# A change to a kernel

A Trainium2 kernel in Tile for eight cores. Each change is traced through the code before it is run; then its result is given, and at the end why.

## The inputs

From the reference program:

~~~python
kernel_name = 'mk_perceiver_d1_seqx_r4_1a2707'
~~~

The reference program's inputs, by name, type and shape, before any split over the cores:

~~~text
x: bfloat16 [4, 256, 256]
ctx_768: bfloat16 [4, 4096, 192]
L0_xattn_wq: bfloat16 [256, 256]
L0_xattn_bq: bfloat16 [256]
L0_xattn_wk: bfloat16 [256, 192]
L0_xattn_bk: bfloat16 [256]
L0_xattn_wv: bfloat16 [256, 192]
L0_xattn_bv: bfloat16 [256]
L0_xattn_wo: bfloat16 [256, 256]
L0_xattn_bo: bfloat16 [256]
L0_attn_w_qkv: bfloat16 [256, 768]
L0_attn_b_qkv: bfloat16 [768]
L0_attn_w_out: bfloat16 [256, 256]
L0_attn_b_out: bfloat16 [256]
L0_ffn_Wr: bfloat16 [256, 16]
L0_ffn_br: bfloat16 [16]
L0_ffn_W1: bfloat16 [16, 256, 1024]
L0_ffn_b1: bfloat16 [16, 1024]
L0_ffn_W2: bfloat16 [16, 1024, 256]
L0_ffn_b2: bfloat16 [16, 256]
~~~

## The kernel

This version passes the check below. Parts that the changes do not touch are left out, as marked.

~~~python
import numpy as np
import ml_dtypes
import concourse.bass as bass
import concourse.tile as tile
from concourse import mybir
BF = mybir.dt.bfloat16
F32 = mybir.dt.float32
AF = mybir.ActivationFunctionType
ALU = mybir.AluOpType
ALL = [list(range(8))]
EPS = 1e-5
SEL = 672
def input_shard_spec():
    b = ("core_a", "core_b")
    return {
        "x": (b, None, None),
        "ctx_768": (b, None, None),
        "L0_xattn_wq": ("hbm", None),
        "L0_xattn_bq": ("hbm",),
        "L0_xattn_wk": ("hbm", None),
        "L0_xattn_bk": ("hbm",),
# ... lines 22 to 32 stand in the diff
    c[:, 328:392] = np.abs(32 + q - key) <= 32
    return c
def _sels():
    out = np.zeros((2, 128, SEL), np.float32)
    for h in range(2):
        o = out[h]
        for s in range(160):
            half, d = (1 - h, s) if s < 32 else (h, s - 32)
            if s < 128:
                if d < 64:
                    o[half * 64 + d, s] = 1.0
                else:
                    o[half * 32 + d - 64, 128 + s] = 1.0
# ... lines 46 to 51 left out
        r = np.arange(64)
        o[r, 608 + (63 - r if h == 0 else r)] = 1.0
    return np.concatenate([out[0], out[1]], axis=1)
def kernel(tc, ins, outs):
    nc = tc.nc
    out = outs[0]
    v, act, pe, pool = nc.vector, nc.scalar, nc.tensor, nc.gpsimd
    bf = ml_dtypes.bfloat16
    cst_d = nc.inline_tensor(_consts().astype(bf), name="cst_d")
    sel_d = nc.inline_tensor(_sels().astype(bf), name="sel_d")
    g = lambda n: ins[n]
    from contextlib import ExitStack
    with ExitStack() as st:
        W = st.enter_context(tc.sbuf_pool(name="wp", bufs=1))
        S = st.enter_context(tc.sbuf_pool(name="sp", bufs=1))
        early = tc.sbuf_pool(name="early", bufs=1)
# ... lines 68 to 80 stand in the diff
        brow = W.tile([128, 128], BF, name="brow")
# ... lines 82 to 88 stand in the diff
        wr_b = W.tile([128, 2, 16], BF, name="wr_b")
        bo_b = W.tile([128, 256], BF, name="bo_b")
        bout_b = W.tile([64, 256], BF, name="bout_b")
        br_b = W.tile([64, 16], BF, name="br_b")
        b2n = W.tile([128, 256], BF, name="b2n")
        W1a = W.tile([128, 12, 2, 1024], BF, name="W1a")
        W2a = W.tile([128, 12, 8, 256], BF, name="W2a")
        pool.memset(brow[:], 0.0)
        pool.memset(b2n[:], 0.0)
        eps_t = W.tile([128, 1], F32, name="eps_t")
        v.memset(eps_t[:], EPS)
        nc.sync.dma_start(out=x_t[:], in_=g("x")[0].rearrange("(h p) d -> p h d", p=128))
        act.dma_start(out=cst[:], in_=cst_d[:, :])
        nc.sync.dma_start(out=wq_n[:], in_=g("L0_xattn_wq")[:, :])
        act.dma_start(out=brow[0:1, :], in_=g("L0_xattn_bq")[:].rearrange("(r p) -> r p", p=128))
        act.dma_start(out=brow[1:2, :], in_=g("L0_xattn_bk")[:].rearrange("(r p) -> r p", p=128))
        act.dma_start(out=brow[2:4, :], in_=g("L0_xattn_bv")[:].rearrange("(r p) -> r p", p=128))
        act.dma_start(out=brow[4:10, :], in_=g("L0_attn_b_qkv")[:].rearrange("(r p) -> r p", p=128))
        nc.sync.dma_start(out=wk_n[:], in_=g("L0_xattn_wk")[:, :])
# ... lines 108 to 114 stand in the diff
        nc.sync.dma_start(out=wr_b[:], in_=g("L0_ffn_Wr")[:, :].rearrange("(t p) d -> p t d", p=128))
        nc.sync.dma_start(out=b1n[:], in_=g("L0_ffn_b1")[:, :].rearrange("e (m p) -> (e m) p", p=128))
        nc.sync.dma_start(out=b2n[0:16, :], in_=g("L0_ffn_b2")[:, :])
        nc.sync.dma_start(out=bo_b[:], in_=g("L0_xattn_bo")[:].unsqueeze(0).to_broadcast([128, 256]))
        nc.sync.dma_start(out=bout_b[:], in_=g("L0_attn_b_out")[:].unsqueeze(0).to_broadcast([64, 256]))
        nc.sync.dma_start(out=br_b[:], in_=g("L0_ffn_br")[:].unsqueeze(0).to_broadcast([64, 16]))
        W1s = [W1a[:, e] for e in range(12)]
        W2s = [W2a[:, e] for e in range(12)]
        def load_expert(e):
            nc.sync.dma_start(out=W1s[e], in_=g("L0_ffn_W1")[e].rearrange("(k p) h -> p k h", p=128))
            nc.sync.dma_start(out=W2s[e], in_=g("L0_ffn_W2")[e].rearrange("(m p) d -> p m d", p=128))
        for e in range(12):
            load_expert(e)
# ... lines 128 to 141 stand in the diff
            act.activation(out=r[:], in_=r[:], func=AF.Exp, scale=-0.5)
            return r
        def layernorm(src, n, dst, name):
            bs = S.tile([n, 6], F32, name=name + "_bs")
            mv = S.tile([n, 2], F32, name=name + "_mv")
            v.bn_stats(out=bs[:], in_=src)
            v.bn_aggr(out=mv[:], in_=bs[:])
            r = rstd_of(mv[:, 1:2].unsqueeze(1), n, 1, name + "_r")
            for d in (dst if isinstance(dst, (list, tuple)) else [dst]):
                v.tensor_scalar(out=d, in0=src, scalar1=mv[:, 0:1], scalar2=r[:, 0, :], op0=ALU.subtract, op1=ALU.mult)
        xh = EP.tile([128, 2, 256], BF, name="xh")
        bs1 = S.tile([128, 2, 6], F32, name="bs1")
        mv1 = S.tile([128, 2, 2], F32, name="mv1")
# ... lines 155 to 158 left out
        for h in range(2):
            v.tensor_scalar(out=xh[:, h, :], in0=x_t[:, h, :], scalar1=mv1[:, h, 0:1], scalar2=r1[:, h, :],
                            op0=ALU.subtract, op1=ALU.mult)
        bT_ps = misc([128, 128], BF)
        pe.transpose(out=bT_ps[:], in_=brow[:], identity=ident)
        bT = W.tile([128, 16], F32, name="bT")
        v.tensor_copy(out=bT[:], in_=bT_ps[:, 0:16])
        bTb = W.tile([128, 16], BF, name="bTb")
        v.tensor_copy(out=bTb[:], in_=bT_ps[:, 0:16])
        wq_ps = misc([128, 2, 128], BF)
        for k in range(2):
            pe.transpose(out=wq_ps[:, k, :], in_=wq_n[:, k * 128:(k + 1) * 128], identity=ident)
        wqT = EP.tile([128, 2, 128], BF, name="wqT")
        v.tensor_copy(out=wqT[:], in_=wq_ps[:])
        wkv_ps = misc([96, 4, 128], BF)
        for i, w in enumerate((wk_n, wv_n)):
            for k in range(2):
                pe.transpose(out=wkv_ps[:, 2 * i + k, :], in_=w[:, k * 96:(k + 1) * 96], identity=ident)
        wkvT = EP.tile([96, 4, 128], BF, name="wkvT")
        v.tensor_copy(out=wkvT[:], in_=wkv_ps[:])
        xT_ps = misc([128, 2, 256])
        first = True
        for k in range(2):
            for h in range(2):
                perm = flip if h == 0 else ident
                for base, d0, n in ((0, 0, 64), (128, 64, 32), (192, 96, 32)):
                    pe.matmul(xT_ps[:, k, base + h * n:base + h * n + n], lhsT=xh[:, h, k * 128:(k + 1) * 128],
                              rhs=perm[:, d0:d0 + n], start=True, stop=True)
        xT = EP.tile([128, 2, 256], BF, name="xT")
        v.tensor_copy(out=xT[:], in_=xT_ps[:])
# ... lines 189 to 200 stand in the diff
            t_ps = misc([96, 2, 4, 128], BF)
            for c in range(2):
                for kk in range(4):
                    pe.transpose(out=t_ps[:, c, kk, :], in_=ctx_n[:, gi * 4 + kk, c * 96:(c + 1) * 96], identity=ident)
            cT = EP.tile([96, 2, 512], BF, name="cT", bufs=2)
            v.tensor_copy(out=cT[:], in_=t_ps[:].rearrange("p c k n -> p c (k n)"))
            yield
            k_ps = misc([128, 512])
            for c in range(2):
                pe.matmul(k_ps[:], lhsT=wkvT[:, c, :], rhs=cT[:, c, :], start=(c == 0), stop=(c == 1))
            v.tensor_scalar(out=KT[:, gi * 512:(gi + 1) * 512], in0=k_ps[:], scalar1=bT[:, 1:2], scalar2=None, op0=ALU.add)
            yield
            v_ps = misc([128, 4, 128])
            for kk in range(4):
                for c in range(2):
                    pe.matmul(v_ps[:, kk, :], lhsT=cT[:, c, kk * 128:(kk + 1) * 128], rhs=wkvT[:, 2 + c, :],
                              start=(c == 0), stop=(c == 1))
# ... lines 218 to 261 stand in the diff
                p()
        def chain(*gens):
            for ge in gens:
                yield from ge
        for gi in range(2):
            for _ in proj(gi):
                pass
        def proj_rest():
            for gi in range(2, 8):
# ... lines 271 to 288 stand in the diff
                r = S.tile([128, 8, 1], F32, name="rA")
                v.reciprocal(out=r[:], in_=accX[:, :, 16:17])
                v.tensor_tensor(out=dst.rearrange("p (i d) -> p i d", d=16), in0=accX[:, :, 0:16],
# ... lines 292 to 345 stand in the diff
        q2T = W.tile([128, 2, 160], F32, name="q2T")
        k2T = W.tile([128, 2, 160], BF, name="k2T")
        def make_oT_E():
            op = misc([128, 2, 128])
            own = W.tile([128, 2, 256], BF, name="ownE")
            v.tensor_copy(out=own[:], in_=oE_all[:, bass.ds(bat, 2), :])
            for s in range(2):
                pe.matmul(op[:, s, :], lhsT=own[:, s, 0:128], rhs=sel[:, 0:128], start=True, stop=False)
                pe.matmul(op[:, s, :], lhsT=own[:, s, 128:256], rhs=sel[:, 128:256], start=False, stop=True)
            v.tensor_copy(out=oT[:, :, 0:128], in_=op[:])
        def make_oT_C():
            op = misc([128, 2, 32])
            own = W.tile([64, 2, 128], BF, name="ownC")
            v.tensor_copy(out=own[:], in_=oC_all[:, bass.ds(bat, 2), :])
            for s in range(2):
                pe.matmul(op[:, s, :], lhsT=own[:, s, :], rhs=sel[0:64, 256:288], start=True, stop=True)
            v.tensor_copy(out=oT[:, :, 128:160], in_=op[:])
        def make_x1(c0, n, name):
            p = misc([n, 256])
            pe.matmul(p[:], lhsT=sel[:, 288 + c0:288 + c0 + n], rhs=x_t[:, 0, :], start=True, stop=False)
            pe.matmul(p[:], lhsT=sel[:, 448 + c0:448 + c0 + n], rhs=x_t[:, 1, :], start=False, stop=False)
            for s in range(2):
                pe.matmul(p[:], lhsT=oT[:, s, c0:c0 + n], rhs=woT[:, s, :], start=False, stop=(s == 1))
            x1 = W.tile([n, 256], F32, name=name)
            v.tensor_tensor(out=x1[:], in0=p[:], in1=xb[0:n, :], op=ALU.add)
            return x1
        def transpose_x(src, n, dst):
            tp = misc([128, 2, n], BF)
            for k in range(2):
                pe.transpose(out=tp[:, k, :], in_=src[:, k * 128:(k + 1) * 128], identity=ident[0:n, 0:n])
            v.tensor_copy(out=dst, in_=tp[:])
        def qk(c0, n):
            for t in range(2):
                p = misc([128, 2, n])
                for w in range(2):
                    for k in range(2):
                        pe.matmul(p[:, w, :], lhsT=wqkv[:, k, w * 256 + t * 128:w * 256 + t * 128 + 128],
                                  rhs=x2T[:, k, c0:c0 + n], start=(k == 0), stop=(k == 1))
                v.tensor_scalar(out=q2T[:, t, c0:c0 + n], in0=p[:, 0, :], scalar1=bT[:, 4 + t:5 + t], scalar2=None, op0=ALU.add)
                v.tensor_scalar(out=k2T[:, t, c0:c0 + n], in0=p[:, 1, :], scalar1=bT[:, 6 + t:7 + t], scalar2=None, op0=ALU.add)
        def self_attn(blk, q0, k0, nk, mask, x1q):
            vp = misc([nk, 256])
            for k in range(2):
                pe.matmul(vp[:], lhsT=x2T[:, k, k0:k0 + nk], rhs=wqkv[:, k, 512:768], start=(k == 0), stop=(k == 1))
            v.tensor_copy(out=V2[0:nk, blk, :, 0:16], in_=vp[:].rearrange("p (i d) -> p i d", d=16))
            Q2 = W.tile([128, 2, 8, 64], BF, name="Q2")
            for t in range(2):
                v.tensor_tensor(out=Q2[:, t], in0=q2T[:, t, q0:q0 + 64].unsqueeze(1).to_broadcast([128, 8, 64]),
                                in1=bd.unsqueeze(2).to_broadcast([128, 8, 64]), op=ALU.mult)
            ps = PS.tile([nk, 2, 512], F32, name="ps")
            e = S.tile([nk, 16, 64], BF, name="e2")
            acc2 = misc([128, 8, 34])
            for t in range(2):
                pe.matmul(ps[:, t, :], lhsT=k2T[:, t, k0:k0 + nk], rhs=Q2[:, t].rearrange("p i q -> p (i q)"), start=True, stop=True)
                et = e[:, 8 * t:8 * t + 8, :]
                act.activation(out=et.rearrange("p i q -> p (i q)"), in_=ps[:, t, :], func=AF.Exp)
                v.tensor_tensor(out=et, in0=et, in1=mask[0:nk, :].unsqueeze(1).to_broadcast([nk, 8, 64]), op=ALU.mult)
            for j in range(8):
                pe.matmul(acc2[:, j, :], lhsT=e[:, 2 * j:2 * j + 2, :].rearrange("p i q -> p (i q)"),
                          rhs=V2[0:nk, blk, 2 * j:2 * j + 2, :].rearrange("p i d -> p (i d)"), start=(j == 0), stop=True,
                          skip_group_check=True)
            r = S.tile([128, 8, 2], F32, name="r2")
            v.reciprocal(out=r[:], in_=acc2[:].rearrange("p j (i d) -> p j i d", d=17)[:, :, :, 16])
            o2 = S.tile([64, 8, 2, 16], BF, name="o2")
            for i in range(2):
                v.tensor_tensor(out=o2[:, :, i, :], in0=acc2[64 * i:64 * i + 64, :, 17 * i:17 * i + 16],
                                in1=r[64 * i:64 * i + 64, :, i:i + 1].to_broadcast([64, 8, 16]), op=ALU.mult)
            o2T = S.tile([128, 2, 64], BF, name="o2T")
            transpose_x(o2[:].rearrange("p j i d -> p (j i d)"), 64, o2T[:])
            p = misc([64, 256])
            for s in range(2):
                pe.matmul(p[:], lhsT=o2T[:, s, :], rhs=wout[:, s, :], start=(s == 0), stop=(s == 1))
            x2 = W.tile([64, 256], F32, name="x2_%d" % blk)
            v.tensor_tensor(out=x2[:], in0=x1q, in1=ab[:], op=ALU.add)
            v.tensor_tensor(out=x2[:], in0=p[:], in1=x2[:], op=ALU.add)
            return x2
# ... lines 422 to 478 stand in the diff
                                  start=(m == 0), stop=(m == 7))
                if blk == 0:
                    v.tensor_copy(out=C_T[:, :, e:e + 1], in_=yp[:, :, 64:65])
                Ge = G[:, e, :].unsqueeze(1).to_broadcast([128, 2, 64])
# ... lines 483 to 493 stand in the diff
                for c in range(2):
                    pe.transpose(out=cp[:, c, :], in_=cb[:, c, :], identity=ident)
                v.tensor_tensor(out=C_n[:], in0=cp[:].rearrange("p c d -> p (c d)"), in1=b2n[:], op=ALU.add)
# ... lines 497 to 503 stand in the diff
                pe.transpose(out=yt[:, c * 128:(c + 1) * 128], in_=ysum[:, c, :], identity=identf[:])
# ... lines 505 to 528 stand in the diff
~~~

## The check

Each version is built for the chip and then run in the instruction-level simulator with its race detector on. The run must end, and the outputs must be finite and agree with the reference within bounds. A version can fail by a data race, a semaphore race, a deadlock, NaN or inf, wrong values, a read of memory that it has not written, or a refusal by the build. The simulator fills memory that was never written with NaN and refuses most reads of bytes that still belong to an earlier tile. Tile gives a tile its slot at its first write; tiles of one tag take their slots in the order in which the code first writes them, while other ready work may be reordered; a deadlock over slots is found when the kernel is built.

## Change 1, to the kernel above

~~~diff
--- before.py
+++ after.py
@@ -22,11 +22,12 @@
         "L0_xattn_wv": ("hbm", None),
     }
 def _consts():
-    c = np.zeros((128, 648), np.float32)
+    c = np.zeros((128, 396), np.float32)
     p = np.arange(128)
     c[p, p] = 1.0
     c[p, 128 + 127 - p] = 1.0
     c[p, 256 + p // 16] = 0.25
+    c[p, 392 + (p // 16) % 4] = 0.25
     q = np.arange(64)
     key = np.arange(128)[:, None]
     c[:, 264:328] = np.where(key < 32, q + key + 1, np.abs(q - (key - 32))) <= 32
@@ -68,13 +69,13 @@
         EP = early.__enter__()
         PS = st.enter_context(tc.psum_pool(name="ps", bufs=2))
         PA = st.enter_context(tc.psum_pool(name="pa", bufs=1))
-        PM = st.enter_context(tc.psum_pool(name="pm", bufs=3))
+        PM = st.enter_context(tc.psum_pool(name="pm", bufs=2))
         pid = nc.partition_id()
         par = pid % 2
         def misc(shape, dt=F32):
             return PM.tile(shape, dt, name="misc", tag="misc")
         x_t = W.tile([128, 2, 256], BF, name="x_t")
-        cst = W.tile([128, 648], BF, name="cst")
+        cst = W.tile([128, 396], BF, name="cst")
         wq_n = EP.tile([128, 256], BF, name="wq_n")
         wk_n = EP.tile([128, 192], BF, name="wk_n")
         wv_n = EP.tile([128, 192], BF, name="wv_n")
@@ -82,7 +83,7 @@
         b1n = W.tile([128, 128], BF, name="b1n")
         ctx_n = EP.tile([128, 32, 192], BF, name="ctx_n")
         ctx_v = g("ctx_768")[0].rearrange("(p k) d -> p k d", k=32)
-        sel_all = EP.tile([128, 2 * SEL], BF, name="sel_all")
+        sel = W.tile([128, SEL], BF, name="sel")
         wo_n = W.tile([128, 2, 256], BF, name="wo_n")
         wqkv = W.tile([128, 2, 768], BF, name="wqkv")
         wout = W.tile([128, 2, 256], BF, name="wout")
@@ -108,7 +109,7 @@
         nc.sync.dma_start(out=wv_n[:], in_=g("L0_xattn_wv")[:, :])
         for c in range(8):
             nc.sync.dma_start(out=ctx_n[:, 4 * c:4 * c + 4, :], in_=ctx_v[:, 4 * c:4 * c + 4, :])
-        nc.sync.dma_start(out=sel_all[:], in_=sel_d[:, :])
+        nc.sync.dma_start(out=sel[:], in_=sel_d[:, bass.ds(par * SEL, SEL)])
         nc.sync.dma_start(out=wo_n[:], in_=g("L0_xattn_wo")[:, :].rearrange("(t p) d -> p t d", p=128))
         nc.sync.dma_start(out=wqkv[:], in_=g("L0_attn_w_qkv")[:, :].rearrange("(t p) d -> p t d", p=128))
         nc.sync.dma_start(out=wout[:], in_=g("L0_attn_w_out")[:, :].rearrange("(t p) d -> p t d", p=128))
@@ -128,14 +129,13 @@
         ident = cst[:, 0:128]
         flip = cst[:, 128:256]
         bd = cst[:, 256:264]
+        bd4 = cst[:, 392:396]
         maskE = cst[:, 264:328]
         maskL = cst[:, 328:392]
         V_t = EP.tile([128, 32, 8, 17], BF, name="V_t")
         pool.memset(V_t[:], 1.0)
         V2 = W.tile([128, 2, 16, 17], BF, name="V2")
         pool.memset(V2[:], 1.0)
-        oE_m = W.tile([128, 256], BF, name="oE_m")
-        pool.memset(oE_m[:], 0.0)
         def rstd_of(var, n, w, name):
             r = S.tile([n, w, 1], F32, name=name)
             act.activation(out=r[:], in_=var, func=AF.Ln, bias=eps_t[0:n, :], scale=1.0)
@@ -189,12 +189,12 @@
         q_ps = misc([128, 256])
         for k in range(2):
             pe.matmul(q_ps[:], lhsT=wqT[:, k, :], rhs=xT[:, k, :], start=(k == 0), stop=(k == 1))
-        QA = EP.tile([128, 8, 128], BF, name="QA")
-        QB = EP.tile([128, 8, 64], BF, name="QB")
+        QA = EP.tile([128, 4, 128], BF, name="QA")
+        QB = EP.tile([128, 4, 64], BF, name="QB")
         QC = EP.tile([128, 8, 64], BF, name="QC")
-        for Q, o, n in ((QA, 0, 128), (QB, 128, 64), (QC, 192, 64)):
-            v.scalar_tensor_tensor(out=Q[:], in0=q_ps[:, o:o + n].unsqueeze(1).to_broadcast([128, 8, n]),
-                                   scalar=bT[:, 0:1], in1=bd.unsqueeze(2).to_broadcast([128, 8, n]),
+        for Q, o, n, m, w in ((QA, 0, 128, bd4, 4), (QB, 128, 64, bd4, 4), (QC, 192, 64, bd, 8)):
+            v.scalar_tensor_tensor(out=Q[:], in0=q_ps[:, o:o + n].unsqueeze(1).to_broadcast([128, w, n]),
+                                   scalar=bT[:, 0:1], in1=m.unsqueeze(2).to_broadcast([128, w, n]),
                                    op0=ALU.add, op1=ALU.mult)
         KT = EP.tile([128, 4096], BF, name="KT")
         def proj(gi):
@@ -218,44 +218,63 @@
             v.tensor_copy(out=V_t[:, gi * 4:gi * 4 + 4, :, 0:16].rearrange("p k i d -> p (k i) d"),
                           in_=v_ps[:].rearrange("p k (i d) -> p (k i) d", d=16))
             yield
-        acc = PA.tile([128, 512], F32, name="acc")
-        accA = acc[:, 0:136].rearrange("p (i d) -> p i d", d=17)
-        accB = acc[:, 136:272].rearrange("p (j d) -> p j d", d=34)
-        accC = acc[:, 272:408].rearrange("p (j d) -> p j d", d=34)
-        started = [False]
+        accs = [PA.tile([128, 512], F32, name="acc%d" % i) for i in range(2)]
+        accA = [a[:, 0:136].rearrange("p (i d) -> p i d", d=17) for a in accs]
+        accB = [a[:, 136:272].rearrange("p (j d) -> p j d", d=34) for a in accs]
+        accC = accs[0][:, 272:408].rearrange("p (j d) -> p j d", d=34)
+        started = [False, False]
+        def av64(accX, cols, rhs, last):
+            for kh in range(2):
+                r = slice(64 * kh, 64 * kh + 64)
+                pe.matmul(accX[kh], lhsT=cols[r], rhs=rhs[r], start=not started[kh], stop=last, skip_group_check=True)
+                started[kh] = True
         def unit_A(kt):
             ps = PS.tile([128, 2, 512], F32, name="ps")
-            for b in range(2):
-                pe.matmul(ps[:, b, :], lhsT=KT[:, kt * 128:(kt + 1) * 128],
-                          rhs=QA[:, 4 * b:4 * b + 4, :].rearrange("p i q -> p (i q)"), start=True, stop=True)
-            eS = EP.tile([128, 8, 128], BF, name="eS", bufs=5)
+            for rr in range(2):
+                r = slice(64 * rr, 64 * rr + 64)
+                pe.matmul(ps[:, rr, :], lhsT=KT[r, kt * 128:(kt + 1) * 128],
+                          rhs=QA[r].rearrange("p i q -> p (i q)"), start=True, stop=True)
+            eS = EP.tile([128, 8, 128], BF, name="eS", bufs=4)
             act.activation(out=eS[:].rearrange("p i q -> p (i q)"), in_=ps[:].rearrange("p b n -> p (b n)"), func=AF.Exp)
             def av():
                 for i in range(8):
-                    pe.matmul(accA[:, i, :], lhsT=eS[:, i, :], rhs=V_t[:, kt, i, :], start=not started[0],
-                              stop=(kt == 31), skip_group_check=True)
-                    started[0] = True
+                    av64([a[:, i, :] for a in accA], eS[:, i, :], V_t[:, kt, i, :], kt == 31)
             return av
-        def unit_BC(kt, Q, accX):
+        def unit_B(kt):
+            ps = PS.tile([128, 2, 512], F32, name="ps")
+            for b in range(2):
+                for rr in range(2):
+                    r = slice(64 * rr, 64 * rr + 64)
+                    pe.matmul(ps[:, rr, 256 * b:256 * b + 256], lhsT=KT[r, (kt + b) * 128:(kt + b + 1) * 128],
+                              rhs=QB[r].rearrange("p i q -> p (i q)"), start=True, stop=True)
+            eS = EP.tile([128, 2, 2, 2, 128], BF, name="eS", bufs=4)
+            act.activation(out=eS[:].rearrange("p r b j q -> p (r b j q)"), in_=ps[:].rearrange("p b n -> p (b n)"), func=AF.Exp)
+            def av():
+                for b in range(2):
+                    for j in range(4):
+                        av64([a[:, j, :] for a in accB], eS[:, j // 2, b, j % 2, :],
+                             V_t[:, kt + b, 2 * j:2 * j + 2, :].rearrange("p i d -> p (i d)"), kt + b == 31)
+            return av
+        def unit_C(kt):
             ps = PS.tile([128, 2, 512], F32, name="ps")
             for b in range(2):
                 pe.matmul(ps[:, b, :], lhsT=KT[:, (kt + b) * 128:(kt + b + 1) * 128],
-                          rhs=Q[:].rearrange("p i q -> p (i q)"), start=True, stop=True)
-            eS = EP.tile([128, 2, 4, 128], BF, name="eS", bufs=5)
+                          rhs=QC[:].rearrange("p i q -> p (i q)"), start=True, stop=True)
+            eS = EP.tile([128, 2, 4, 128], BF, name="eS", bufs=4)
             act.activation(out=eS[:].rearrange("p b j q -> p (b j q)"), in_=ps[:].rearrange("p b n -> p (b n)"), func=AF.Exp)
             def av():
                 for b in range(2):
                     for j in range(4):
-                        pe.matmul(accX[:, j, :], lhsT=eS[:, b, j, :],
+                        pe.matmul(accC[:, j, :], lhsT=eS[:, b, j, :],
                                   rhs=V_t[:, kt + b, 2 * j:2 * j + 2, :].rearrange("p i d -> p (i d)"),
-                                  start=not started[0], stop=(kt + b == 31), skip_group_check=True)
-                        started[0] = True
+                                  start=(kt + b + j == 0), stop=(kt + b == 31), skip_group_check=True)
             return av
-        def run(units, side, lag=2):
+        def run(units, side, lag=2, per=1):
             pend = []
             for u in units:
                 pend.append(u())
-                next(side, None)
+                for _ in range(per):
+                    next(side, None)
                 if len(pend) > lag:
                     pend.pop(0)()
             for p in pend:
@@ -271,18 +290,10 @@
                 for _ in proj(gi):
                     yield
                     yield
-        units = []
-        for kt in range(0, 32, 2):
-            units += [lambda kt=kt: unit_A(kt), lambda kt=kt: unit_A(kt + 1), lambda kt=kt: unit_BC(kt, QB, accB)]
-        run(units, proj_rest())
-        sel = W.tile([128, SEL], BF, name="sel")
-        v.tensor_copy(out=sel[:], in_=sel_all[:, bass.ds(par * SEL, SEL)])
-        orderf = W.tile([64, 64], F32, name="orderf")
-        v.tensor_copy(out=orderf[:], in_=sel[0:64, 608:672])
-        def gather(mine, every, rows):
+        def gather(mine, every):
             with tc.collective(replica_groups=ALL, shared_outs=[every], sems=1) as cc:
                 (recv,) = cc.sems
-                inc = cc.remote_dma_broadcast_einops(every, mine, remote_sem=recv, repeat="R p f -> S p R f")
+                cc.remote_dma_broadcast_einops(every, mine, remote_sem=recv, repeat="R p f -> S p R f")
                 cc.wait_inc(recv, 16, acquire=[every])
         def normalize(accX, n, dst):
             if n == 128:
@@ -292,54 +303,56 @@
                                 in1=r[:].to_broadcast([128, 8, 16]), op=ALU.mult)
             else:
                 r = S.tile([128, 4, 2], F32, name="rB")
-                v.reciprocal(out=r[:], in_=accX[:].rearrange("p j (i d) -> p j i d", d=17)[:, :, :, 16])
+                v.reciprocal(out=r[:], in_=accX.rearrange("p j (i d) -> p j i d", d=17)[:, :, :, 16])
                 dd = dst.rearrange("p (j i d) -> p j i d", i=2, d=16)
                 for i in range(2):
                     v.tensor_tensor(out=dd[:, :, i, :], in0=accX[64 * i:64 * i + 64, :, 17 * i:17 * i + 16],
                                     in1=r[64 * i:64 * i + 64, :, i:i + 1].to_broadcast([64, 4, 16]), op=ALU.mult)
-        oE_all = W.tile([128, 8, 256], BF, name="oE_all", tag="every", bufs=2)
-        normalize(accA, 128, oE_m[:, 0:128])
-        normalize(accB, 64, oE_m[0:64, 128:256])
-        gather(oE_m[:], oE_all[:], 128)
-        run([lambda kt=kt: unit_BC(kt, QC, accC) for kt in range(0, 32, 2)], iter(()))
-        oC_m = W.tile([64, 128], BF, name="oC_m")
-        oC_all = W.tile([64, 8, 128], BF, name="oC_all")
-        normalize(accC, 64, oC_m[:])
-        gather(oC_m[:], oC_all[:], 64)
-        early.__exit__(None, None, None)
-        LP = st.enter_context(tc.sbuf_pool(name="late", bufs=2, reuse_waits="tile"))
-        W1b = LP.tile([128, 4, 2, 1024], BF, name="W1b", bufs=1)
-        W2b = LP.tile([128, 4, 8, 256], BF, name="W2b", bufs=1)
-        W1s += [W1b[:, e] for e in range(4)]
-        W2s += [W2b[:, e] for e in range(4)]
-        for e in range(12, 16):
-            load_expert(e)
+        orderf = W.tile([64, 64], F32, name="orderf")
         woT = W.tile([128, 2, 256], BF, name="woT")
-        wo_ps = misc([128, 2, 256], BF)
-        for t in range(2):
-            for o in range(2):
-                pe.transpose(out=wo_ps[:, t, o * 128:(o + 1) * 128], in_=wo_n[:, o, t * 128:(t + 1) * 128], identity=ident)
-        v.tensor_copy(out=woT[:], in_=wo_ps[:])
-        b1T_ps = misc([128, 128], BF)
-        pe.transpose(out=b1T_ps[:], in_=b1n[:], identity=ident)
         b1T = W.tile([128, 16, 8], BF, name="b1T")
         nb1 = W.tile([128, 16, 8], BF, name="nb1")
-        v.tensor_copy(out=b1T[:].rearrange("p e m -> p (e m)"), in_=b1T_ps[:])
-        v.tensor_scalar(out=nb1[:].rearrange("p e m -> p (e m)"), in0=b1T_ps[:], scalar1=-1.0, scalar2=None, op0=ALU.mult)
         wr_f = W.tile([128, 2, 16], F32, name="wr_f")
-        v.tensor_copy(out=wr_f[:], in_=wr_b[:])
         identf = W.tile([128, 128], F32, name="identf")
-        v.tensor_copy(out=identf[:], in_=ident)
-        xb_ps = misc([128, 256])
-        for t in range(2):
-            pe.matmul(xb_ps[:], lhsT=bTb[:, 2 + t:3 + t].to_broadcast([128, 128]), rhs=woT[:, t, :], start=(t == 0), stop=(t == 1))
         xb = W.tile([128, 256], F32, name="xb")
-        v.tensor_tensor(out=xb[:], in0=xb_ps[:], in1=bo_b[:], op=ALU.add)
-        ab_ps = misc([64, 256])
-        for t in range(2):
-            pe.matmul(ab_ps[:], lhsT=bTb[:, 8 + t:9 + t].to_broadcast([128, 64]), rhs=wout[:, t, :], start=(t == 0), stop=(t == 1))
         ab = W.tile([64, 256], F32, name="ab")
-        v.tensor_tensor(out=ab[:], in0=ab_ps[:], in1=bout_b[:], op=ALU.add)
+        def later_weights():
+            v.tensor_copy(out=orderf[:], in_=sel[0:64, 608:672])
+            v.tensor_copy(out=wr_f[:], in_=wr_b[:])
+            v.tensor_copy(out=identf[:], in_=ident)
+            yield
+            wo_ps = misc([128, 2, 256], BF)
+            for t in range(2):
+                for o in range(2):
+                    pe.transpose(out=wo_ps[:, t, o * 128:(o + 1) * 128], in_=wo_n[:, o, t * 128:(t + 1) * 128], identity=ident)
+            v.tensor_copy(out=woT[:], in_=wo_ps[:])
+            b1T_ps = misc([128, 128], BF)
+            pe.transpose(out=b1T_ps[:], in_=b1n[:], identity=ident)
+            v.tensor_copy(out=b1T[:].rearrange("p e m -> p (e m)"), in_=b1T_ps[:])
+            v.tensor_scalar(out=nb1[:].rearrange("p e m -> p (e m)"), in0=b1T_ps[:], scalar1=-1.0, scalar2=None, op0=ALU.mult)
+            yield
+            xb_ps = misc([128, 256])
+            for t in range(2):
+                pe.matmul(xb_ps[:], lhsT=bTb[:, 2 + t:3 + t].to_broadcast([128, 128]), rhs=woT[:, t, :], start=(t == 0), stop=(t == 1))
+            v.tensor_tensor(out=xb[:], in0=xb_ps[:], in1=bo_b[:], op=ALU.add)
+            ab_ps = misc([64, 256])
+            for t in range(2):
+                pe.matmul(ab_ps[:], lhsT=bTb[:, 8 + t:9 + t].to_broadcast([128, 64]), rhs=wout[:, t, :], start=(t == 0), stop=(t == 1))
+            v.tensor_tensor(out=ab[:], in0=ab_ps[:], in1=bout_b[:], op=ALU.add)
+            yield
+        units = []
+        for kt in range(0, 32, 2):
+            units += [lambda kt=kt: unit_A(kt), lambda kt=kt: unit_A(kt + 1), lambda kt=kt: unit_B(kt)]
+        run(units, chain(proj_rest(), later_weights()))
+        oE_m = W.tile([128, 256], BF, name="oE_m")
+        oE_all = W.tile([128, 8, 256], BF, name="oE_all", tag="every", bufs=2)
+        pool.memset(oE_m[:], 0.0)
+        accS = S.tile([128, 272], F32, name="accS")
+        v.tensor_copy(out=accS[:], in_=accs[1][:, 0:272])
+        v.tensor_tensor(out=accS[:], in0=accs[0][:, 0:272], in1=accS[:], op=ALU.add)
+        normalize(accS[:, 0:136].rearrange("p (i d) -> p i d", d=17), 128, oE_m[:, 0:128])
+        normalize(accS[:, 136:272].rearrange("p (j d) -> p j d", d=34), 64, oE_m[0:64, 128:256])
+        gather(oE_m[:], oE_all[:])
         bat = (pid // 2) * 2
         oT = W.tile([128, 2, 160], BF, name="oT")
         x2T = W.tile([128, 2, 160], BF, name="x2T")
@@ -422,57 +435,60 @@
         C_T = W.tile([128, 2, 16], F32, name="C_T")
         C_n = W.tile([128, 256], BF, name="C_n")
         def moe(blk, x2):
-            xf = S.tile([64, 256], F32, name="x3f")
+            SU = S
+            xf = S.tile([64, 256], F32, name="x3f%d" % blk)
             layernorm(x2[:], 64, xf[:], "ln3")
             tp = misc([128, 2, 64])
             for k in range(2):
                 pe.transpose(out=tp[:, k, :], in_=xf[:, k * 128:(k + 1) * 128], identity=orderf[:])
-            x3f = S.tile([128, 2, 64], F32, name="x3Tf")
+            x3f = S.tile([128, 2, 64], F32, name="x3Tf%d" % blk)
             v.tensor_copy(out=x3f[:], in_=tp[:])
-            x3T = S.tile([128, 2, 64], BF, name="x3T")
+            x3T = S.tile([128, 2, 64], BF, name="x3T%d" % blk)
             v.tensor_copy(out=x3T[:], in_=tp[:])
             lp = misc([64, 16])
             for k in range(2):
                 pe.matmul(lp[:], lhsT=x3f[:, k, :], rhs=wr_f[:, k, :], start=(k == 0), stop=(k == 1))
-            lg = S.tile([64, 16], F32, name="lg")
+            lg = S.tile([64, 16], F32, name="lg%d" % blk)
             v.tensor_tensor(out=lg[:], in0=lp[:], in1=br_b[:], op=ALU.add)
-            mx = S.tile([64, 8], F32, name="mx")
+            mx = S.tile([64, 8], F32, name="mx%d" % blk)
             v.max(out=mx[:], in_=lg[:])
-            nm = S.tile([64, 1], F32, name="nm")
+            nm = S.tile([64, 1], F32, name="nm%d" % blk)
             v.tensor_scalar(out=nm[:], in0=mx[:, 0:1], scalar1=-1.0, scalar2=None, op0=ALU.mult)
-            ex = S.tile([64, 16], F32, name="ex")
-            sm = S.tile([64, 1], F32, name="sm")
+            ex = S.tile([64, 16], F32, name="ex%d" % blk)
+            sm = S.tile([64, 1], F32, name="sm%d" % blk)
             act.activation(out=ex[:], in_=lg[:], func=AF.Exp, bias=nm[:], scale=1.0, accum_out=sm[:])
-            rs = S.tile([64, 1], F32, name="rs")
+            rs = S.tile([64, 1], F32, name="rs%d" % blk)
             v.reciprocal(out=rs[:], in_=sm[:])
-            gt = S.tile([64, 16], F32, name="gt")
+            gt = S.tile([64, 16], F32, name="gt%d" % blk)
             v.scalar_tensor_tensor(out=gt[:], in0=lg[:], scalar=mx[:, 1:2], in1=ex[:], op0=ALU.is_ge, op1=ALU.mult)
-            gb = S.tile([64, 128], BF, name="gb")
+            gb = S.tile([64, 128], BF, name="gb%d" % blk)
             v.memset(gb[:], 0.0)
             v.tensor_scalar(out=gb[:, 0:16], in0=gt[:], scalar1=rs[:], scalar2=None, op0=ALU.mult)
             gp = misc([128, 64], BF)
             pe.transpose(out=gp[:], in_=gb[:], identity=ident[0:64, 0:64])
-            gT = S.tile([128, 64], BF, name="gT")
+            gT = S.tile([128, 64], BF, name="gT%d" % blk)
             v.tensor_copy(out=gT[:], in_=gp[:])
             gps = PS.tile([128, 16, 64], F32, name="gps", tag="ps")
             for e in range(16):
                 pe.matmul(gps[:, e, :], lhsT=ident[:, e:e + 1].to_broadcast([128, 128]), rhs=gT[:], start=(e % 8 == 0), stop=True, skip_group_check=True)
-            G = LP.tile([128, 16, 64], F32, name="G")
+            G = S.tile([128, 16, 64], BF, name="G%d" % blk)
             v.tensor_copy(out=G[:], in_=gps[:])
-            ysum = S.tile([128, 2, 64], F32, name="ysum")
-            for e in range(16):
-                hp = misc([128, 8, 64])
+            yield
+            ysum = S.tile([128, 2, 64], F32, name="ysum%d" % blk)
+            n = 65 if blk == 0 else 64
+            def w1(e):
+                hp = misc([128, 8, 64]) if blk == 0 else PS.tile([128, 8, 64], F32, name="hp", tag="ps")
                 for m in range(8):
                     for k in range(2):
                         pe.matmul(hp[:, m, :], lhsT=W1s[e][:, k, m * 128:(m + 1) * 128], rhs=x3T[:, k, :],
                                   start=(k == 0), stop=(k == 1))
-                u = LP.tile([128, 8, 66], BF, name="u")
+                u = SU.tile([128, 8, 66], BF, name="u", tag="u%d" % blk, bufs=2)
                 v.tensor_tensor(out=u[:, :, 0:64], in0=hp[:], in1=nb1[:, e, :].unsqueeze(2).to_broadcast([128, 8, 64]), op=ALU.max)
-                n = 64
                 if blk == 0:
-                    n = 65
-                    v.tensor_copy(out=u[:, :, 64:65], in_=b1T[:, e, :].unsqueeze(2))
-                yp = misc([128, 2, 66])
+                    pool.tensor_copy(out=u[:, :, 64:65], in_=b1T[:, e, :].unsqueeze(2))
+                return u
+            def w2(e, u):
+                yp = PA.tile([128, 2, 66], F32, name="yp", tag="acc1")
                 for c in range(2):
                     for m in range(8):
                         pe.matmul(yp[:, c, 0:n], lhsT=W2s[e][:, m, c * 128:(c + 1) * 128], rhs=u[:, m, 0:n],
@@ -483,11 +499,19 @@
                 if e == 0:
                     v.tensor_tensor(out=ysum[:], in0=yp[:, :, 0:64], in1=Ge, op=ALU.mult)
                 else:
-                    yg = S.tile([128, 2, 64], F32, name="yg")
+                    yg = S.tile([128, 2, 64], F32, name="yg%d" % blk, bufs=2)
                     v.tensor_tensor(out=yg[:], in0=yp[:, :, 0:64], in1=Ge, op=ALU.mult)
                     pool.tensor_tensor(out=ysum[:], in0=ysum[:], in1=yg[:], op=ALU.add)
+            prev = None
+            for e in range(17):
+                cur = w1(e) if e < 16 else None
+                yield
+                if prev is not None:
+                    w2(e - 1, prev)
+                    yield
+                prev = cur
             if blk == 0:
-                cb = S.tile([128, 2, 128], BF, name="cb")
+                cb = S.tile([128, 2, 128], BF, name="cb%d" % blk)
                 v.memset(cb[:], 0.0)
                 v.tensor_copy(out=cb[:, :, 0:16], in_=C_T[:])
                 cp = misc([128, 2, 128], BF)
@@ -497,7 +521,7 @@
             yo = misc([64, 256])
             pe.matmul(yo[:], lhsT=gT[:], rhs=C_n[:], start=True, stop=False)
             pe.matmul(yo[:], lhsT=orderf[:], rhs=x2[:], start=False, stop=True)
-            x2c = S.tile([64, 256], F32, name="x2c")
+            x2c = S.tile([64, 256], F32, name="x2c%d" % blk)
             v.tensor_copy(out=x2c[:], in_=yo[:])
             yt = misc([64, 256])
             for c in range(2):
@@ -505,24 +529,58 @@
             res = W.tile([64, 256], BF, name="res%d" % blk)
             v.tensor_tensor(out=res[:], in0=yt[:], in1=x2c[:], op=ALU.add)
             every = W.tile([64, 8, 256], BF, name="every%d" % blk, tag="every", bufs=2)
-            gather(res[:], every[:], 64)
+            gather(res[:], every[:])
             ev = every[:].rearrange("p (b h) f -> p h b f", h=2)
             nc.sync.dma_start(out=out[:, 64 - 64 * blk:128 - 64 * blk, :].rearrange("b p f -> p b f"), in_=ev[:, 0])
-            act.dma_start(out=out[:, 128 + 64 * blk:192 + 64 * blk, :].rearrange("b p f -> p b f"), in_=ev[:, 1])
-        make_oT_E()
-        x1E = make_x1(0, 128, "x1E")
-        xh2 = W.tile([128, 256], BF, name="xh2E")
-        layernorm(x1E[:], 128, xh2[:], "ln2E")
-        transpose_x(xh2, 128, x2T[:, :, 0:128])
-        x1Eq = make_x1(32, 64, "x1Eq")
-        qk(0, 128)
-        x2E = self_attn(0, 32, 0, 128, maskE, x1Eq[:])
-        moe(0, x2E)
-        make_oT_C()
-        x1L = make_x1(96, 64, "x1L")
-        xh2L = W.tile([64, 256], BF, name="xh2L")
-        layernorm(x1L[:], 64, xh2L[:], "ln2L")
-        transpose_x(xh2L, 64, x2T[:, :, 96:160])
-        qk(96, 64)
-        x2L = self_attn(1, 96, 64, 96, maskL, x1L[:])
-        moe(1, x2L)
+            nc.sync.dma_start(out=out[:, 128 + 64 * blk:192 + 64 * blk, :].rearrange("b p f -> p b f"), in_=ev[:, 1])
+        def chain_E():
+            make_oT_E()
+            yield
+            x1E = make_x1(0, 128, "x1E")
+            xh2 = W.tile([128, 256], BF, name="xh2E")
+            layernorm(x1E[:], 128, xh2[:], "ln2E")
+            yield
+            transpose_x(xh2, 128, x2T[:, :, 0:128])
+            x1Eq = make_x1(32, 64, "x1Eq")
+            yield
+            qk(0, 128)
+            yield
+            x2E = self_attn(0, 32, 0, 128, maskE, x1Eq[:])
+            yield
+            yield from moe(0, x2E)
+        def chain_L():
+            make_oT_C()
+            yield
+            x1L = make_x1(96, 64, "x1L")
+            xh2L = W.tile([64, 256], BF, name="xh2L")
+            layernorm(x1L[:], 64, xh2L[:], "ln2L")
+            yield
+            transpose_x(xh2L, 64, x2T[:, :, 96:160])
+            yield
+            qk(96, 64)
+            yield
+            x2L = self_attn(1, 96, 64, 96, maskL, x1L[:])
+            yield
+            yield from moe(1, x2L)
+        E = chain_E()
+        run([lambda kt=kt: unit_C(kt) for kt in range(0, 32, 2)], E)
+        oC_m = W.tile([64, 128], BF, name="oC_m")
+        oC_all = W.tile([64, 8, 128], BF, name="oC_all")
+        normalize(accC, 64, oC_m[:])
+        gather(oC_m[:], oC_all[:])
+        early.__exit__(None, None, None)
+        LP = st.enter_context(tc.sbuf_pool(name="late", bufs=2, reuse_waits="tile"))
+        W1b = LP.tile([128, 4, 2, 1024], BF, name="W1b", bufs=1)
+        W2b = LP.tile([128, 4, 8, 256], BF, name="W2b", bufs=1)
+        W1s += [W1b[:, e] for e in range(4)]
+        W2s += [W2b[:, e] for e in range(4)]
+        for e in range(12, 16):
+            load_expert(e)
+        L = chain_L()
+        live = [L, E]
+        while live:
+            for ge in list(live):
+                try:
+                    next(ge)
+                except StopIteration:
+                    live.remove(ge)
~~~

### Trace

1. The diff in order:
   - `_consts`: 648 to 396 columns, new `c[p, 392 + (p // 16) % 4] = 0.25`; `cst` follows; new view `bd4 = cst[:, 392:396]`.
   - `PM` bufs 3 to 2. `PA` gets `acc0` and `acc1` in place of `acc`.
   - `sel` is loaded by one DMA at `bass.ds(par * SEL, SEL)`; `sel_all` goes.
   - `QA`, `QB` shrink to 4 heads; `unit_A`, `unit_B` and `av64` split the contraction into 64-row halves; `unit_C` is separate; `eS` bufs 5 to 4.
   - `later_weights` moves into the first run's side work. `oE_m` is created later; `accS` sums the two accumulators.
   - `moe` becomes a generator: per-block names in `S`, `u` in tag `u0`/`u1`, `yp` in tag `acc1`, `hp` of block 1 in tag `ps`, `G` in BF.
   - `chain_E` runs beside `unit_C`, then alternates with `chain_L`; `early` exits between. One output DMA moves to sync.

2. Constants. 128+128+8+64+64 = 392, plus 4 = 396, so `bd4` is inside and written on every partition. `sel` has 672 columns and `sel_d` 1344; par is 0 or 1, so the slice ends at 672 or 1344. `sel` is written whole by the DMA before any reader in code. Closed.

3. PSUM banks. `ps` is [128,2,512] F32, 2 banks times 2 = 4. `acc0` and `acc1` take 2, `misc` 2. The total is 8 of 8. `yp` names tag `acc1` and is 528 bytes; `gps` is 4096 bytes, exactly a `ps` slot; `hp` is 2048 bytes, one bank. It fits.

4. `unit_A`. For rr=1, `KT[64:128, ...]` meets `QA[64:128]`; row p has head p//16 = 4+i and `bd4` keeps `(p//16)%4 == i`. So `ps[:, rr, i*128+q]` is head 4rr+i, and the flattened `eS[:, i, :]` is head i of 8. May row tiles 0 and 64 hit one bank? The Trainium skill's PSUM page says different row tiles must not write one bank at the same time. rr picks the bank (`ps[:, rr, :]`), so they do not.

5. `unit_B`. Bank rr holds b at 256*b, with 4 heads of 64. `eS[r, b, j, q]` puts pair j%2 of half r at 128 columns. `av` uses `eS[:, j // 2, b, j % 2, :]` with V heads 2j, 2j+1; j=3 gives r=1, second pair, heads 6 and 7. Right. The `start=True` of b=1 clears bits of a bank whose b=0 data is complete; only bits go, data stays.

6. `av64`. kh=0 writes `accs[0]`, kh=1 `accs[1]`: one bank per row tile. The first A product (i=0) has start on both, later ones find clear bits and overwrite, then accumulate. `started` is per bank and shared by A and B, so no second start clears partial sums. B's last is kt=30, b=1, giving 31. Closed.

7. `unit_C` starts again in `acc0` at columns 272:408: `start=(kt + b + j == 0)` is true once, at kt=0, b=0, j=0. Could that spoil A and B? Their matmuls are complete before the `accS` add reads `accs[0][:, 0:272]`; that add comes earlier in code and shares the bank, so the start is ordered behind it. j=1..3 of b=0 overwrite on clear bits; b=1 has start false and accumulates.

8. `accS`: copy of `accs[1][:, 0:272]`, then an add with one PSUM and one SBUF input, legal for VectorE. Columns 0:136 and 136:272 are all written. `normalize` for B reads partitions 64:128 of both `accS` and `r`, the same start quadrant. `oE_m` is memset before it is partly filled and sent.

9. Side work of the first run. There are 48 units, one `next` each. `proj_rest` has 6 groups × 3 yields × 2 = 36; `later_weights` then takes nexts 37, 38, 39. So `woT`, `xb`, `ab`, `orderf`, `identf` are written before `chain_E`. For gi=7, kt=28 is first used at unit 42 and its projection ends by next 36.

10. `chain_E` in the C run: 16 nexts. Five are attention, the sixth the router, the seventh w1(0), the eighth w1(1), the ninth w2(0), and the sixteenth w1(5). Experts stay under 12, so `W1b` is not needed yet. It uses no tile of `early`: `sel`, `x_t`, `wo_n` and `cst` are in `W`.

11. Does `yp` collide with `acc1`? The last access to `accs[1]` is the copy to `accS`; `unit_C` uses `accs[0]` only. The first `yp` write follows and takes the freed slot.

12. Slot deadlock. Each `misc` tile is read out before its step yields; `acc2` is first written after `vp` has been written and copied, and `yo` is copied to `x2c` before `yt`. `u` has at most `prev` and `cur` alive: w1(2) asks for u0's slot after w2(0). `eS` has k, k-1, k-2 alive, 3 of 4. `every`: `oE_all`, `every0`, `every1` over two slots; `oE_all` has its last read in `make_oT_E`. No cycle.

13. Interleaving of L and E. `x2T`, `q2T` and `k2T` columns 96:128 are rewritten by L; E's attention, its fifth next, is traced before L exists, and L needs 64:96 from E, already written. `ln3_*`, `e2`, `o2`, `Q2` are used inside one step. Does L read `C_n` before E writes it? Each chain has 39 yields. E has used 16, so its closing step is loop trip 24; L's is trip 40. Written first. The gathers keep the order E, C, block 0, block 1 on every core.

14. Expert steps. `pool.tensor_copy` moves `b1T` to `u`, both SBUF. Column 65 of `u` is not written and n=65 stops before it. `G` in BF copies sums of one BF `gT` value selected by an identity column, so nothing is lost. `W1s[12..15]` are appended before E reaches e=12.

15. SBUF space, bytes per partition at 32-byte padding. `W`: W1a and W2a 98304, `every` 8192, the rest 33536; 140032. `S`: 9216 for each block (G 2048, u 2112, yg 1024, x3f 1024, x2c 1024, others 1984), `cb0` 512, common tiles 4448 (e2 2048, accS 1088, others 1312); 23392. `early`: ctx_n 12288, V_t 8704, KT 8192, eS 8192, cT 4096, others 7424; 48896. Sum 212320. The SBUF page of the Trainium skill gives about 208 KiB usable. Spare is about 500 bytes: tight, but under. `late` is 32768, less than `early`.

16. Weighing. No step found a fault. The riskiest new accesses are the split accumulations, closed by `accX[kh]` giving each row tile its own bank, and `yp` in tag `acc1`, closed by the earlier `accS` copy. The thin space margin is the main residual doubt. The forecast is a pass.

Verdict before the run: it passes the check (chance of passing: 80 in 100).

### Result

The version passed the check.

## Why change 1 passed

A near version deadlocked:

~~~text
concourse.bass_interp.DeadlockException: Deadlock detected!
Tile x3T_2328 (needed by I-2329, InstTensorCopy from kernel.py::449) is waiting for a slot of tag 'x3T' (without tag= or offset=, a tile's tag is its name) of pool 'sp' (bufs=1); all of that tag's slots are held by x3T_1706.
Tile misc_2372 (needed by I-2373, InstMatmult from kernel.py::485) is waiting for a slot of tag 'misc' (without tag= or offset=, a tile's tag is its name) of pool 'pm' (bufs=2); all of that tag's slots are held by misc_2323, misc_2349.
[cut]
~~~

From that version to this one (the hunks that bear on the fault; 10 others are left out):

~~~diff
--- before.py
+++ after.py
@@ -439,43 +437,43 @@
         def moe(blk, x2):
             SU = S
-            xf = S.tile([64, 256], F32, name="x3f")
+            xf = S.tile([64, 256], F32, name="x3f%d" % blk)
             layernorm(x2[:], 64, xf[:], "ln3")
             tp = misc([128, 2, 64])
             for k in range(2):
                 pe.transpose(out=tp[:, k, :], in_=xf[:, k * 128:(k + 1) * 128], identity=orderf[:])
-            x3f = S.tile([128, 2, 64], F32, name="x3Tf")
+            x3f = S.tile([128, 2, 64], F32, name="x3Tf%d" % blk)
             v.tensor_copy(out=x3f[:], in_=tp[:])
-            x3T = S.tile([128, 2, 64], BF, name="x3T")
+            x3T = S.tile([128, 2, 64], BF, name="x3T%d" % blk)
             v.tensor_copy(out=x3T[:], in_=tp[:])
             lp = misc([64, 16])
             for k in range(2):
                 pe.matmul(lp[:], lhsT=x3f[:, k, :], rhs=wr_f[:, k, :], start=(k == 0), stop=(k == 1))
-            lg = S.tile([64, 16], F32, name="lg")
+            lg = S.tile([64, 16], F32, name="lg%d" % blk)
             v.tensor_tensor(out=lg[:], in0=lp[:], in1=br_b[:], op=ALU.add)
-            mx = S.tile([64, 8], F32, name="mx")
+            mx = S.tile([64, 8], F32, name="mx%d" % blk)
             v.max(out=mx[:], in_=lg[:])
-            nm = S.tile([64, 1], F32, name="nm")
+            nm = S.tile([64, 1], F32, name="nm%d" % blk)
             v.tensor_scalar(out=nm[:], in0=mx[:, 0:1], scalar1=-1.0, scalar2=None, op0=ALU.mult)
-            ex = S.tile([64, 16], F32, name="ex")
-            sm = S.tile([64, 1], F32, name="sm")
+            ex = S.tile([64, 16], F32, name="ex%d" % blk)
+            sm = S.tile([64, 1], F32, name="sm%d" % blk)
             act.activation(out=ex[:], in_=lg[:], func=AF.Exp, bias=nm[:], scale=1.0, accum_out=sm[:])
-            rs = S.tile([64, 1], F32, name="rs")
+            rs = S.tile([64, 1], F32, name="rs%d" % blk)
             v.reciprocal(out=rs[:], in_=sm[:])
-            gt = S.tile([64, 16], F32, name="gt")
+            gt = S.tile([64, 16], F32, name="gt%d" % blk)
             v.scalar_tensor_tensor(out=gt[:], in0=lg[:], scalar=mx[:, 1:2], in1=ex[:], op0=ALU.is_ge, op1=ALU.mult)
-            gb = S.tile([64, 128], BF, name="gb")
+            gb = S.tile([64, 128], BF, name="gb%d" % blk)
             v.memset(gb[:], 0.0)
             v.tensor_scalar(out=gb[:, 0:16], in0=gt[:], scalar1=rs[:], scalar2=None, op0=ALU.mult)
             gp = misc([128, 64], BF)
             pe.transpose(out=gp[:], in_=gb[:], identity=ident[0:64, 0:64])
-            gT = S.tile([128, 64], BF, name="gT")
+            gT = S.tile([128, 64], BF, name="gT%d" % blk)
             v.tensor_copy(out=gT[:], in_=gp[:])
             gps = PS.tile([128, 16, 64], F32, name="gps", tag="ps")
             for e in range(16):
                 pe.matmul(gps[:, e, :], lhsT=ident[:, e:e + 1].to_broadcast([128, 128]), rhs=gT[:], start=(e % 8 == 0), stop=True, skip_group_check=True)
-            G = S.tile([128, 16, 64], BF, name="G", bufs=2)
+            G = S.tile([128, 16, 64], BF, name="G%d" % blk)
             v.tensor_copy(out=G[:], in_=gps[:])
             yield
-            ysum = S.tile([128, 2, 64], F32, name="ysum", bufs=2)
+            ysum = S.tile([128, 2, 64], F32, name="ysum%d" % blk)
             n = 65 if blk == 0 else 64
             def w1(e):
~~~

The place most likely to break is the overlap of the two block chains. While `live = [L, E]` alternates, E's `moe(0, x2E)` is suspended in its expert loop, and every later `w1(e)` reads `rhs=x3T[:, k, :]`. L reaches its own router before E has finished. `S` has bufs=1 and a tile's tag is its name, so L's long-lived tiles need tags, or a second slot, of their own. The line that keeps this right is `x3T = S.tile([128, 2, 64], BF, name="x3T%d" % blk)`; `gT%d` does the same for `gT`; `G` and `ysum` already had `bufs=2` in the near version, so renaming them removes no wait.

In the near version the name is `x3T`, and the message says the second `x3T` waits for the one slot, held by `x3T_1706`. L's copy from `tp` therefore stalls, so L's `tp` keeps a `misc` slot. The message shows both `misc` slots held, by `misc_2323` and `misc_2349`, and another `misc` tile waiting. By the numbering, `misc_2323` is likely L's `tp` and `misc_2349` L's `gp`, whose copy waits for the one slot of `gT`; the waiter, at line 485, is likely E's next `hp`. E then cannot finish its reads of the old `x3T`, which closes the cycle. The rule comes from the message: one tag, bufs=1, one live tile. Ten other hunks differ too and are not printed; the part of the message that is shown names only the tags `x3T` and `misc`.

On a chip. No chip run of this version is shown, and a pass in the simulator leaves that open.

The trace in hindsight. Step 12 decided it, but thinly: it argued `misc`, `u`, `eS` and `every` and never named `x3T%d`, the renaming that the near version's deadlock turns on; step 1 only listed "per-block names in `S`".

Step 13: "Each chain has 39 yields". `chain_E` and `chain_L` each yield 5 times, `moe` once, then 17 plus 16 in the loop: 39, correct. `ln3_*` is indeed used inside one step.

Step 12: "Each `misc` tile is read out before its step yields" holds for the printed lines.

Step 12: "u0's slot after w2(0)" is right.

Step 15's sums, its "others" included, recount from the printed tiles, apart from the small `r1` in left-out lines; the pass settles that the kernel fits, not the size of the spare.

Step 16: the riskiest accesses named leave out the shared-name hazard.

To carry over. When two generator chains that call one function are interleaved, list every tile in a bufs=1 pool that lives across a yield, and check that each chain gives it its own tag, or that its tag has a second slot.
